# Phase-one batch pipeline: regrouped transposes and statistics matmuls, reordered factor scaling, a new gate on the input prefetch, and a finer split of the Chebyshev-table maximum

A Trainium2 kernel in raw Bass, reviewed for correctness before it was run.

## The reference

~~~python
import numpy as np
import jax
import jax.numpy as jnp
def _softmax(x, axis=-1):
    return jax.nn.softmax(x, axis=axis)
def _gelu(x):
    return jax.nn.gelu(x, approximate=True)
def _silu(x):
    return jax.nn.silu(x)
def _sigmoid(x):
    return jax.nn.sigmoid(x)
def _layernorm(x, axis=-1, eps=1e-5):
    m = jnp.mean(x, axis=axis, keepdims=True)
    v = jnp.var(x, axis=axis, keepdims=True)
    return (x - m) / jnp.sqrt(v + eps)
def _scatter_add(tgt, idx, src, axis=0):
    return tgt.at[idx].add(src)
def _segment_sum(src, seg, n):
    return jax.ops.segment_sum(src, seg, n)
kernel_name = 'mk_metaformer_d1_conv_nchw1024_568e23'
def setup_inputs(seed: int = 0):
    np.random.seed(seed)
    _w = jnp.asarray
    def _rec_inputs():
        import jax
        import jax.numpy as jnp
        _gk = jax.random.key(seed)
        x = -0.0005963 + 1.001 * jax.random.normal(jax.random.fold_in(_gk, 1), (16, 1024, 12, 16), jnp.float32)
        return x
    x = _rec_inputs()
    def _L0_conv_setup():
        import jax, jax.numpy as jnp
        import numpy as np
        B, N, T, F, K = (16, 1024, 12, 16, 3)
        key = jax.random.key(seed)
        ks = jax.random.split(key, 14)
        u = lambda k, shp: jax.random.uniform(k, shp, dtype=jnp.float32)
        x = jax.random.normal(ks[0], (B, N, T, F), dtype=jnp.float32)
        cheb = jax.random.normal(ks[1], (K, N, N), dtype=jnp.float32) * (1.0 / np.sqrt(N))
        return {'x': x, 't': 0, 'cheb': cheb, 'W1': u(ks[2], (T,)), 'W2': u(ks[3], (F, T)), 'W3': u(ks[4], (F,)), 'bs': u(ks[5], (1, N, N)), 'Vs': u(ks[6], (N, N)), 'U1': u(ks[7], (N,)), 'U2': u(ks[8], (F, N)), 'U3': u(ks[9], (F,)), 'be': u(ks[10], (1, T, T)), 'Ve': u(ks[11], (T, T)), 'Theta': u(ks[12], (K, F, F))}
    _L0_conv_all = _L0_conv_setup()
    _L0_conv_in = {k: v for k, v in _L0_conv_all.items() if k in ('cheb', 'W1', 'W2', 'W3', 'bs', 'Vs', 'U1', 'U2', 'U3', 'be', 'Ve', 'Theta', )}
    del _L0_conv_all
    def _L0_ffn_setup():
        import jax, jax.numpy as jnp
        import numpy as np
        B, S, D, E, R, TOP_K = (4, 4096, 1024, 10, 4, 2)
        SCALING = 1.0 / R
        key = jax.random.key(seed)
        ks = jax.random.split(key, 7)
        return {'x': jax.random.normal(ks[0], (B, S, D), dtype=jnp.float32), 'W_base': jax.random.normal(ks[1], (D, D), dtype=jnp.float32) * D ** (-0.5), 'b_base': jax.random.normal(ks[2], (D,), dtype=jnp.float32) * 0.02, 'gate_W': jax.random.normal(ks[3], (E, D), dtype=jnp.float32) * D ** (-0.5), 'gate_b': jax.random.normal(ks[4], (E,), dtype=jnp.float32) * 0.02, 'lora_down': jax.random.normal(ks[5], (E, R, D), dtype=jnp.float32) * D ** (-0.5), 'lora_up': jax.random.normal(ks[6], (E, D, R), dtype=jnp.float32) * R ** (-0.5)}
    _L0_ffn_all = _L0_ffn_setup()
    _L0_ffn_in = {k: v for k, v in _L0_ffn_all.items() if k in ('W_base', 'b_base', 'gate_W', 'gate_b', 'lora_down', 'lora_up', )}
    del _L0_ffn_all
    return {
        "x": x,
        "L0_conv_cheb": _L0_conv_in["cheb"],
        "L0_conv_W1": _L0_conv_in["W1"],
        "L0_conv_W2": _L0_conv_in["W2"],
        "L0_conv_W3": _L0_conv_in["W3"],
        "L0_conv_bs": _L0_conv_in["bs"],
        "L0_conv_Vs": _L0_conv_in["Vs"],
        "L0_conv_U1": _L0_conv_in["U1"],
        "L0_conv_U2": _L0_conv_in["U2"],
        "L0_conv_U3": _L0_conv_in["U3"],
        "L0_conv_be": _L0_conv_in["be"],
        "L0_conv_Ve": _L0_conv_in["Ve"],
        "L0_conv_Theta": _L0_conv_in["Theta"],
        "L0_ffn_W_base": _L0_ffn_in["W_base"],
        "L0_ffn_b_base": _L0_ffn_in["b_base"],
        "L0_ffn_gate_W": _L0_ffn_in["gate_W"],
        "L0_ffn_gate_b": _L0_ffn_in["gate_b"],
        "L0_ffn_lora_down": _L0_ffn_in["lora_down"],
        "L0_ffn_lora_up": _L0_ffn_in["lora_up"],
    }
def reference(x, L0_conv_cheb, L0_conv_W1, L0_conv_W2, L0_conv_W3, L0_conv_bs, L0_conv_Vs, L0_conv_U1, L0_conv_U2, L0_conv_U3, L0_conv_be, L0_conv_Ve, L0_conv_Theta, L0_ffn_W_base, L0_ffn_b_base, L0_ffn_gate_W, L0_ffn_gate_b, L0_ffn_lora_down, L0_ffn_lora_up):
    import jax
    import jax.numpy as jnp
    def _L0_conv_ref(x, t, cheb, W1, W2, W3, bs, Vs, U1, U2, U3, be, Ve, Theta):
        import jax, jax.numpy as jnp
        import numpy as np
        B, N, T, F, K = (16, 1024, 12, 16, 3)
        xp = jnp.transpose(x, (0, 1, 3, 2))
        lhs_t = jnp.einsum('bnft,n->btf', xp, U1) @ U2
        rhs_t = jnp.einsum('f,bnft->bnt', U3, xp)
        prod_t = jnp.einsum('btn,bnu->btu', lhs_t, rhs_t)
        E = jnp.einsum('tu,buv->btv', Ve, jax.nn.sigmoid(prod_t + be))
        E = jax.nn.softmax(E, axis=1)
        x_tat = jnp.einsum('bnft,btu->bnfu', xp, E)
        lhs_s = jnp.einsum('bnft,t->bnf', x_tat, W1) @ W2
        rhs_s = jnp.einsum('f,bnft->btn', W3, x_tat)
        prod_s = jnp.einsum('bnt,btm->bnm', lhs_s, rhs_s)
        S = jnp.einsum('nm,bmv->bnv', Vs, jax.nn.sigmoid(prod_s + bs))
        S = jax.nn.softmax(S, axis=1)
        rhs_c = jnp.einsum('kij,bij,bift->kbjft', cheb, S, x_tat)
        out = jax.nn.relu(jnp.einsum('kbjft,kfo->bjot', rhs_c, Theta))
        return jnp.transpose(out, (0, 1, 3, 2))
    def _L0_ffn_ref(x, W_base, b_base, gate_W, gate_b, lora_down, lora_up):
        import jax, jax.numpy as jnp
        import numpy as np
        B, S, D, E, R, TOP_K = (4, 4096, 1024, 10, 4, 2)
        SCALING = 1.0 / R
        base_out = jnp.einsum('bsd,od->bso', x, W_base) + b_base
        logits = jnp.einsum('bsd,ed->bse', x, gate_W) + gate_b
        top_vals, top_idx = jax.lax.top_k(logits, TOP_K)
        top_w = jax.nn.softmax(top_vals, axis=-1)
        weights = jnp.sum(top_w[..., None] * jax.nn.one_hot(top_idx, E, dtype=x.dtype), axis=-2)
        h = jnp.einsum('bsd,erd->bser', x, lora_down)
        h = h * weights[..., None]
        lora_out = jnp.einsum('bser,edr->bsd', h, lora_up) * SCALING
        return base_out + lora_out
    def _gn(v, G=32, eps=1e-5):
        B_, C_, H_, W_ = v.shape
        g = v.reshape(B_, G, C_ // G, H_, W_)
        m = jnp.mean(g, axis=(2, 3, 4), keepdims=True)
        s = jnp.var(g, axis=(2, 3, 4), keepdims=True)
        return ((g - m) / jnp.sqrt(s + eps)).reshape(v.shape)
    def _ln_c(v, eps=1e-6):
        m = jnp.mean(v, axis=1, keepdims=True)
        s = jnp.var(v, axis=1, keepdims=True)
        return (v - m) / jnp.sqrt(s + eps)
    def _ln_t(v, eps=1e-5):
        m = jnp.mean(v, axis=-1, keepdims=True)
        s = jnp.var(v, axis=-1, keepdims=True)
        return (v - m) / jnp.sqrt(s + eps)
    def _to_tokens(v):
        B_, C_, H_, W_ = v.shape
        return v.reshape(B_, C_, H_ * W_).transpose(0, 2, 1)
    def _from_tokens(t, like):
        B_, C_, H_, W_ = like.shape
        return t.transpose(0, 2, 1).reshape(B_, C_, H_, W_)
    x = x + _L0_conv_ref(_ln_c(x), 0, L0_conv_cheb, L0_conv_W1, L0_conv_W2, L0_conv_W3, L0_conv_bs, L0_conv_Vs, L0_conv_U1, L0_conv_U2, L0_conv_U3, L0_conv_be, L0_conv_Ve, L0_conv_Theta)
    t = _to_tokens(x)
    t = t + _L0_ffn_ref(_ln_t(t), L0_ffn_W_base, L0_ffn_b_base, L0_ffn_gate_W, L0_ffn_gate_b, L0_ffn_lora_down, L0_ffn_lora_up)
    x = _from_tokens(t, x)
    return x
_drawn_inputs = setup_inputs
def setup_inputs(seed=0):
    import zlib
    import numpy as np
    out = dict(_drawn_inputs(seed))
    spreads = {}
    factors = {'L0_conv_cheb': 2.684,
     'L0_conv_W1': 6.865,
     'L0_conv_W2': 4.019,
     'L0_conv_W3': 3.633,
     'L0_conv_bs': 23.052,
     'L0_conv_U1': 3.38,
     'L0_conv_U2': 3.192,
     'L0_conv_U3': 3.915,
     'L0_conv_be': 64.0,
     'L0_conv_Ve': 2.707,
     'L0_conv_Theta': 4.501,
     'L0_ffn_b_base': 3.974,
     'L0_ffn_gate_b': 4.118}
    for name, (base, spread) in spreads.items():
        noise = np.random.default_rng([zlib.crc32(name.encode()), seed]).standard_normal(out[name].shape)
        drawn = base * np.exp(spread * noise) if base else spread * noise
        out[name] = jnp.asarray(drawn.astype(out[name].dtype))
    for name, factor in factors.items():
        out[name] = (out[name] * factor).astype(out[name].dtype)
    return out
~~~

## The kernel before

This version passed the check below.

Parts that the change does not touch are left out, as marked.

~~~python
import concourse.bass as bass
from concourse import mybir
from contextlib import ExitStack
B, N, T, F, K = 16, 1024, 12, 16, 3
P = 128
NT = N // P
C = T * F
HC = C // 2
HT = T // 2
KC = K * C
EXP, RANK = 10, 4
GC = EXP + EXP * RANK
GP = 64
PAIRS = B // 2
TOK = 2 * C
TG = TOK // HC
X_UP, K_UP = 256.0, 256.0
Y_UP = 32.0
V_UP, SIG_UP = 4096.0, 16384.0
CH_UP = 8192.0
W_UP, Z_UP = 4096.0, 256.0
def metaformer_program(nc, a, out):
    f32, f16, i32, u32 = mybir.dt.float32, mybir.dt.float16, mybir.dt.int32, mybir.dt.uint32
    ALU, ACT, AX = mybir.AluOpType, mybir.ActivationFunctionType, mybir.AxisListType
    ABSMAX = bass.bass_isa.ReduceOp.absmax
    def wait(eng, sem, value):
        if not (isinstance(value, int) and value <= 0):
            eng.wait_ge(sem, value)
    y_d = nc.dram_tensor("y_scratch", (B, P, NT, 2, KC), f16).ap()
    lr_d = nc.dram_tensor("lr_scratch", (B, 48, 2, N), f16).ap()
    x2_d = nc.dram_tensor("x2_scratch", (B, N, C), f32).ap()
# ... lines 32 to 35 left out
    with root:
        def make(stack):
            def sb(name, shape, dt=f32):
                return stack.enter_context(nc.sbuf_tensor(name, shape, dt))
            def ps(name, shape, dt=f32):
                return stack.enter_context(nc.psum_tensor(name, shape, dt))
            def sem(name):
                return stack.enter_context(nc.semaphore(name))
# ... lines 44 to 57 left out
        NEWTON = 12
# ... lines 59 to 64 left out
        s_rootc = rsem("s_rootc")
        THETA, W1, W2, W3, VS, CHEB, WB, GD = range(8)
        mid = ExitStack()
        with mid:
            msb, mps, msem = make(mid)
            cheb = msb("cheb", [P, K, NT, N])
            vt = msb("vt_split", [P, 2, NT, N], f16)
            with ExitStack() as st:
                sb, ps, sem = make(st)
                amax = sb("amax", [P, 8])
                am_all = sb("am_all", [P, 8])
                vmax = sb("vmax", [P, NT])
                chmax = sb("chmax", [P, 8])
                wmax = sb("wmax", [P, 8])
                wstage = sb("wstage", [P, N])
                gstage = sb("gstage", [P, NT, GC])
                ua = sb("ua", [P, NT, 18])
                uas = sb("uas", [HC, 18])
                sel_t = sb("sel_t", [HC, 2, T])
                sel_u3 = sb("sel_u3", [HC, 2, T])
                sel_f = sb("sel_f", [HC, F])
                thr = sb("thr", [HC, K, F])
                w2r = sb("w2r", [HC, 48])
                w3r = sb("w3r", [HC, 1])
                iw = sb("iw", [T, 16])
# ... lines 90 to 129 left out
                p_e = ps("p_e", [P, 512])
                names = ("c uas uasc aA allA pA vs vmax aB allB pB cheb w chmax wmax aC gd allC pC vh vl cp nmean sq newt rs nmr v q qt qs dg rg rgs "
                         "prod zt tanh sg el emx eex erc et etr erep er kf klf kh kl klh kll tr xth xtl lr lrh lrl lrst y yh yl").split()
                s = {n: sem("s1_" + n) for n in names}
                s_x = [sem(f"s1_x{i}") for i in range(2)]
# ... lines 135 to 142 left out
                with nc.Block() as block:
                    @block.sync
                    def _(sp):
                        sp.dma_start(xf[:, 0], x_b[0]).then_inc(s_x[0], 16)
                        sp.dma_start(ua[:, :, :], a["ua"].rearrange("(t p) c -> p t c", p=P)).then_inc(s["c"], 16)
                        for dst, src in ((ident, "ident"), (lrm, "lrm"), (sel_t, "sel_t"), (sel_u3, "sel_u3"), (sel_f, "sel_f"),
                                         (thr, "thr"), (w2r, "w2r"), (w3r, "w3r"), (iw, "iw"), (be, "be"), (vet, "vet")):
                            d = dst[:, :, :] if len(dst.shape) == 3 else dst[:, :]
                            sp.dma_start(d, a[src]).then_inc(s["c"], 16)
                        sp.dma_start(xf[:, 1], x_b[1]).then_inc(s_x[1], 16)
                        def step(i, par, p, load):
                            if load:
                                sp.wait_ge(s["tr"], 4 * i)
                                sp.dma_start(xf[:, 1 - par], x_b[i + 1]).then_inc(s_x[1 - par], 16)
                            if p is not None:
                                for t in range(NT):
                                    sp.wait_ge(s["yl"], 8 * p + t + 1)
                                    sp.dma_start(y_d[p, :, t], yt[:, t % 4, :, :]).then_inc(s_yst[t % 4], 16)
                                    if t == 5:
                                        sp.wait_ge(s["lrl"], 2 * p + 2)
                                        for g in range(2):
                                            sp.dma_start(lr_d[p, :, g], lrt[64 * g:64 * g + 48, :]).then_inc(s["lrst"], 16)
                        step(1, 1, 0, True)
                        with sp.Fori(1, B // 2 - 1) as d:
                            step(2 * d, 0, 2 * d - 1, True)
                            step(2 * d + 1, 1, 2 * d, True)
                        step(B - 2, 0, B - 3, True)
                        step(B - 1, 1, B - 2, False)
                        step(None, 0, B - 1, False)
# ... lines 172 to 175 left out
                    def _(pool):
                        nc.gpsimd.memset(ones[:, :], 1.0 / N).then_inc(s_rootc, 1)
                        nc.gpsimd.memset(amax[:, :], 0.0).then_inc(s_rootc, 1)
                        nc.gpsimd.memset(klf[:, :, :], 0.0).then_inc(s_rootc, 1)
                        nc.gpsimd.memset(rg[:, :], 0.0).then_inc(s_rootc, 1)
                        nc.gpsimd.memset(sgt[:, :], 0.0).then_inc(s_rootc, 1)
                        pool.wait_ge(s["aA"], 4)
                        nc.gpsimd.partition_all_reduce(am_all[:, 0:4], amax[:, 0:4], P, ABSMAX).then_inc(s["allA"], 1)
                        pool.dma_start(cheb[:, 1], a["vst"].rearrange("(t p) n -> p t n", p=P)).then_inc(s["vs"], 16)
                        for k in (0, 2):
                            pool.dma_start(cheb[:, k], a["cheb"][:, k]).then_inc(s["cheb"], 16)
                        pool.dma_start(gstage[:, :, :], a["gt"].rearrange("(t p) e -> p t e", p=P)).then_inc(s["gd"], 16)
                        pool.dma_start(wstage[:, :], a["wt"][P:2 * P, :]).then_inc(s["w"], 16)
                        def x_low(i, par):
                            pool.wait_ge(s["xth"], 2 * i + 1)
# ... lines 191 to 198 left out
                        pool.wait_ge(s["aB"], 1)
                        nc.gpsimd.partition_all_reduce(am_all[:, VS:VS + 1], amax[:, VS:VS + 1], P, ABSMAX).then_inc(s["allB"], 1)
                        x_low(1, 1)
                        pool.wait_ge(s["vl"], NT)
                        pool.dma_start(cheb[:, 1], a["cheb"][:, 1]).then_inc(s["cheb"], 16)
                        with pool.Fori(1, B // 2 - 1) as d:
                            x_low(2 * d, 0)
                            x_low(2 * d + 1, 1)
                            pool.wait_ge(s["wmax"], d)
                            pool.dma_start(wstage[:, :], a["wt"].rearrange("(t p) o -> t p o", p=P)[d + 1]).then_inc(s["w"], 16)
                        x_low(B - 2, 0)
                        x_low(B - 1, 1)
                        pool.wait_ge(s["wmax"], NT - 1)
                        pool.dma_start(wstage[:, :], a["wt"][0:P, :]).then_inc(s["w"], 16)
                        pool.wait_ge(s["aC"], 3)
                        nc.gpsimd.partition_all_reduce(am_all[:, CHEB:8], amax[:, CHEB:8], P, ABSMAX).then_inc(s["allC"], 1)
                    @block.vector
                    def _(dve):
# ... lines 217 to 223 left out
                        def powers(link, lo, hi):
                            link(nc.vector.tensor_scalar(am_all[:, lo:hi], am_all[:, lo:hi], 1e-30, None, ALU.max))
                            link(nc.vector.tensor_scalar(p2[:, lo:hi].bitcast(u32), am_all[:, lo:hi].bitcast(u32), 0x7F800000,
                                                         None, ALU.bitwise_and))
                            link(nc.vector.reciprocal(rp2[:, lo:hi], p2[:, lo:hi]))
                        dve.wait_ge(s["c"], 16 * 12)
                        dve.wait_ge(s_rootc, 5)
                        nc.vector.tensor_reduce(amax[0:HC, THETA:THETA + 1], thr[:, :, :], AX.XY, ALU.max,
                                                apply_absolute_value=True).then_inc(s["aA"], 1)
                        nc.vector.tensor_copy(amax[0:T, W1:W1 + 1], iw[:, 12:13]).then_inc(s["aA"], 1)
                        nc.vector.tensor_reduce(amax[0:HC, W2:W2 + 1], w2r[:, :], AX.X, ALU.max,
                                                apply_absolute_value=True).then_inc(s["aA"], 1)
                        nc.vector.tensor_copy(amax[0:HC, W3:W3 + 1], w3r[:, :]).then_inc(s["aA"], 1)
                        dve.wait_ge(s["uas"], 1)
                        nc.vector.tensor_scalar(uas[:, :], p_s[0:HC, 0:18], float(N), None, ALU.mult).then_inc(s["uasc"], 1)
# ... lines 239 to 251 left out
                            dve.wait_ge(s["lrh"], 2 * p + h + 1)
                            wait(dve, s["lrst"], 32 * p)
                            nc.vector.scalar_tensor_tensor(lrt[:, 512 * h:512 * h + 512], p_t[0:112, h, :], 1.0 / (X_UP * K_UP),
                                                           mh[:, h, :], ALU.mult, ALU.subtract).then_inc(s["lrl"], 1)
                        def y_low(p, t):
                            if p is None:
                                return
                            dve.wait_ge(s["yh"], 8 * p + t + 1)
                            nc.vector.scalar_tensor_tensor(
                                yt[:, t % 4, 1, :].rearrange("p (h c) -> p h c", h=2), p_y[:, t % 2, :, 0:KC // 2],
                                Y_UP / (X_UP * K_UP), yt[:, t % 4, 0, :].rearrange("p (h c) -> p h c", h=2),
                                ALU.mult, ALU.subtract).then_inc(s["yl"], 1)
                        def tables(part, d):
                            if part == 1:
                                dve.wait_ge(s["cheb"], 16 * K)
                                nc.vector.tensor_reduce(chmax[:, bass.ts(d, 1)], cheb[:, :, :, :].rearrange("p k t j -> p (k t j)")
                                                        [:, bass.ts(d, K * NT * N // 8)], AX.X, ALU.max,
                                                        apply_absolute_value=True).then_inc(s["chmax"], 1)
                            else:
                                dve.wait_ge(s["w"], 16 * NT if isinstance(d, int) else 16 * d)
                                nc.vector.tensor_reduce(wmax[:, bass.ts(d, 1)], wstage[:, :], AX.X, ALU.max,
                                                        apply_absolute_value=True).then_inc(s["wmax"], 1)
                        def vs_max(lo, hi):
                            for t in range(lo, hi):
                                if t == 0:
                                    dve.wait_ge(s["vs"], 16)
                                nc.vector.tensor_reduce(vmax[:, t:t + 1], cheb[:, 1, t, :], AX.X, ALU.max,
                                                        apply_absolute_value=True).then_inc(s["vmax"], 1)
                        def vs_scale():
                            dve.wait_ge(s["vmax"], NT)
                            nc.vector.tensor_reduce(amax[:, VS:VS + 1], vmax[:, :], AX.X, ALU.max).then_inc(s["aB"], 1)
                            dve.wait_ge(s["allB"], 1)
                            link = linker(s["pB"])
                            powers(link, VS, VS + 1)
                            link(nc.vector.tensor_scalar(fac[:, 1:2], p2[:, VS:VS + 1], 1.0 / (V_UP * SIG_UP), None, ALU.mult))
                            link(nc.vector.tensor_scalar(fac[:, 4:5], rp2[:, VS:VS + 1], V_UP, None, ALU.mult))
                        def v_low(t):
                            dve.wait_ge(s["vh"], t + 1)
                            nc.vector.scalar_tensor_tensor(vt[:, 1, t, :], cheb[:, 1, t, :], fac[:, 4:5], vt[:, 0, t, :],
                                                           ALU.mult, ALU.subtract).then_inc(s["vl"], 1)
                        def factors(p, pp):
                            dve.wait_ge(s["erep"], p + 1)
                            nc.vector.tensor_copy(er[:, :, :], p_e[0:HC, 64:96].rearrange("p (h u) -> p h u", h=2)).then_inc(s["er"], 1)
# ... lines 295 to 311 left out
                            nc.vector.scalar_tensor_tensor(kx[:, pp, 1], kf[:, :, :, :, :].rearrange("p h k u o -> p h (k u o)"), K_UP,
                                                           kx[:, pp, 0], ALU.mult, ALU.subtract).then_inc(s["kl"], 1)
                        def step(i, par, p, d):
                            first = isinstance(i, int) and i == 0
                            second = isinstance(i, int) and i == 1
                            if p is not None:
                                factors(p, 1 - par)
                            if i is None:
                                lr_low(p, 0)
                                y_low(p, 0)
                                lr_low(p, 1)
                                y_low(p, 1)
                                tables(1, 0)
                                y_low(p, 2)
                                y_low(p, 3)
                                tables(0, 0)
                                for t in range(4, NT):
                                    y_low(p, t)
                                return
                            dve.wait_ge(s["q"], i + 1)
                            wait(dve, s["sq"], 2 * i)
                            nc.vector.tensor_scalar(nmean[:, :], p_s[0:HC, 0:P].rearrange("p (h c) -> p h c", h=2)[:, :, 17], -1.0 / N,
                                                    None, ALU.mult).then_inc(s["nmean"], 1)
                            if not first and not second:
                                tables(par, d)
                            dve.wait_ge(s["sq"], 2 * i + 2)
                            newton_rsqrt(dve, ss[:, :], 1.0 / N, nv[:, :], nb[:, :], ng[:, :], nh[:, :], s["newt"],
                                         NEWTON * i, 1e-6)
                            nc.vector.tensor_scalar(rs[:, :], ng[:, :], X_UP, None, ALU.mult).then_inc(s["rs"], 1)
                            dve.wait_ge(s["nmean"], i + 1)
                            for h in range(2):
                                nc.vector.scalar_tensor_tensor(qt[:, h, :], uas[:, :], nmean[:, h:h + 1], p_s[0:HC, 64 * h:64 * h + 18],
                                                               ALU.mult, ALU.add).then_inc(s["qt"], 1)
                            dve.wait_ge(s["rs"], i + 1)
                            nc.vector.tensor_tensor(nmr[:, :], nmean[:, :], rs[:, :], ALU.mult).then_inc(s["nmr"], 1)
                            y_low(p, 0)
                            dve.wait_ge(s["qt"], 2 * i + 2)
# ... lines 349 to 354 left out
                            y_low(p, 1)
                            if first:
                                vs_max(0, 4)
                            dve.wait_ge(s["rg"], i + 1)
                            wait(dve, s["prod"], i)
                            nc.vector.tensor_copy(rg[:, 0:32].rearrange("p (a t) -> p a t", a=2)[:, :, 0:T],
                                                  p_e[0:F, 0:32].rearrange("p (a t) -> p a t", a=2)[:, :, 0:T]).then_inc(s["rgs"], 1)
                            y_low(p, 2)
                            dve.wait_ge(s["prod"], i + 1)
                            wait(dve, s["tanh"], i)
                            nc.vector.tensor_tensor(zt[:, :], p_e[0:T, 32:32 + T], be[:, :], ALU.add).then_inc(s["zt"], 1)
                            y_low(p, 3)
                            if first:
                                vs_max(4, NT)
                            dve.wait_ge(s["tanh"], i + 1)
                            wait(dve, s["el"], i)
                            nc.vector.tensor_scalar(sgt[:, 0:T], tht[:, :], 0.5, 0.5, ALU.mult, ALU.add).then_inc(s["sg"], 1)
                            y_low(p, 4)
                            lr_low(p, 0)
                            dve.wait_ge(s["el"], i + 1)
                            wait(dve, s["eex"], i)
                            nc.vector.tensor_reduce(emx[:, :], p_e[0:T, 48:48 + T], AX.X, ALU.max, negate=True).then_inc(s["emx"], 1)
                            if first:
                                vs_scale()
                            dve.wait_ge(s["eex"], i + 1)
                            nc.vector.reciprocal(erc[:, :], esm[:, :]).then_inc(s["erc"], 1)
                            y_low(p, 5)
                            dve.wait_ge(s["erc"], i + 1)
                            nc.vector.tensor_scalar(et[:, :], eex[:, :], erc[:, 0:1], None, ALU.mult).then_inc(s["et"], 1)
                            lr_low(p, 1)
                            dve.wait_ge(s["et"], i + 1)
                            wait(dve, s["erep"], i)
                            nc.vector.tensor_copy(etr[:, :, :, :].rearrange("p h t f -> p (h t) f"),
                                                  et[:, :].unsqueeze(2).broadcast_to([T, T, F])).then_inc(s["etr"], 1)
                            y_low(p, 6)
                            y_low(p, 7)
                            if second:
                                for t in range(NT):
                                    v_low(t)
                        batch_steps(dve, step)
                        dve.wait_ge(s["gd"], 16)
                        nc.vector.tensor_reduce(amax[:, GD:GD + 1], gstage[:, :, :], AX.XY, ALU.max, apply_absolute_value=True).then_inc(s["aC"], 1)
                        dve.wait_ge(s["chmax"], 8)
                        nc.vector.tensor_reduce(amax[:, CHEB:CHEB + 1], chmax[:, :], AX.X, ALU.max).then_inc(s["aC"], 1)
                        dve.wait_ge(s["wmax"], 8)
                        nc.vector.tensor_reduce(amax[:, WB:WB + 1], wmax[:, :], AX.X, ALU.max).then_inc(s["aC"], 1)
                        dve.wait_ge(s["allC"], 1)
                        link = linker(s["pC"])
                        powers(link, CHEB, 8)
                        link(nc.vector.tensor_scalar(fac[:, 2:3], rp2[:, CHEB:CHEB + 1], CH_UP, None, ALU.mult))
                        link(nc.vector.scalar_tensor_tensor(fac[:, 3:4], p2[:, CHEB:CHEB + 1], 1.0 / (CH_UP * Y_UP),
                                                            p2[:, THETA:THETA + 1], ALU.mult, ALU.mult))
                    @block.scalar
                    def _(act):
                        def lr_high(p, h):
                            if p is None:
# ... lines 411 to 425 left out
                        def x_copy(i, r):
                            act.wait_ge(s["tr"], 4 * i + r + 1)
                            h, q = r // 2, r % 2
                            nc.scalar.activation(xr[:, h, 512 * q:512 * q + 512], p_t[0:HC, q, :],
                                                 ACT.Copy).then_inc(s["cp"], 1)
                        def factors(p, pp):
                            act.wait_ge(s["klf"], 3 * p + 3)
                            nc.scalar.activation(kl[:, pp, 0], klf[:, :, :], ACT.Copy, scale=K_UP).then_inc(s["klh"], 1)
# ... lines 434 to 436 left out
                        def step(i, par, p, d):
                            if i is None:
                                factors(p, 1 - par)
                                lr_high(p, 0)
                                y_high(p, 0)
                                lr_high(p, 1)
                                for t in range(1, NT):
                                    y_high(p, t)
                                return
                            wait(act, s["xtl"], 2 * i - 1)
                            x_copy(i, 0)
                            x_copy(i, 1)
                            if p is not None:
                                factors(p, 1 - par)
                            wait(act, s["xtl"], 2 * i)
                            x_copy(i, 2)
                            x_copy(i, 3)
                            act.wait_ge(s["cp"], 4 * i + 4)
                            act.wait_ge(s["nmean"], i + 1)
                            for h in range(2):
                                wait(act, s["sq"], 2 * i + h)
                                nc.scalar.activation(junk[:, :], xr[:, h, :], ACT.Square, bias=nmean[:, h:h + 1],
                                                     accum_out=ss[:, h:h + 1]).then_inc(s["sq"], 1)
                            y_high(p, 0)
                            y_high(p, 1)
                            act.wait_ge(s["nmr"], i + 1)
                            wait(act, s["y"], 8 * (i - 1))
                            x_high(par, 0)
                            y_high(p, 2)
                            y_high(p, 3)
# ... lines 467 to 479 left out
                            y_high(p, 7)
                            if isinstance(i, int) and i == 1:
                                act.wait_ge(s["pB"], 5)
                                for t in range(NT):
                                    nc.scalar.activation(vt[:, 0, t, :], cheb[:, 1, t, :], ACT.Copy, scale=fac[:, 4:5]).then_inc(s["vh"], 1)
                        act.wait_ge(s["pA"], 10)
                        batch_steps(act, step)
                    @block.tensor
                    def _(pe):
# ... lines 489 to 509 left out
                        def transposes(i, par, r):
# ... lines 511 to 513 left out
                            for t in range(4):
                                last = nc.tensor.transpose(p_t[0:HC, q, t * P:(t + 1) * P],
                                                           xf[:, par, 4 * q + t, h * HC:(h + 1) * HC], ident[:, :])
                            last.then_inc(s["tr"], 1)
                        def replicate(p):
                            pe.wait_ge(s["etr"], p + 1)
                            for h in range(2):
                                last = nc.tensor.matmul(p_e[0:HC, 64 + 16 * h:64 + 16 * h + 16],
                                                        etr[:, h].rearrange("p t f -> p (t f)"), iw[:, :], start=True, stop=True)
                            last.then_inc(s["erep"], 1)
                        def step(i, par, p, d):
                            pp = 1 - par
                            if i is not None:
                                if isinstance(i, int):
                                    pe.wait_ge(s_x[par], 16 * (i // 2) + 16)
                                else:
                                    pe.wait_ge(s_x[par], 16 * d + 16)
                                if p is not None:
                                    wait(pe, s["lrl"], 2 * p)
                                transposes(i, par, 0)
                                transposes(i, par, 1)
                            if p is not None:
                                replicate(p)
                            if i is not None:
                                wait(pe, s["qt"], 2 * i)
                                for h in range(2):
                                    for t in range(NT):
                                        last = nc.tensor.matmul(p_s[0:HC, 64 * h:64 * h + 18], xf[:, par, t, h * HC:(h + 1) * HC], ua[:, t, :],
                                                                start=(t == 0), stop=(t == NT - 1))
                                last.then_inc(s["q"], 1)
                                transposes(i, par, 2)
                                transposes(i, par, 3)
                            if p is not None:
                                pe.wait_ge(s["kll"], p + 1)
                                pe.wait_ge(s["xtl"], 2 * p + 2)
                                if i is not None:
                                    pe.wait_ge(s["cp"], 4 * i + 3)
                                lr(p, pp, 0)
                                if i is not None:
                                    pe.wait_ge(s["cp"], 4 * i + 4)
                                lr(p, pp, 1)
                                pe.wait_ge(s["kl"], p + 1)
                            for t in range(3):
                                y(p, pp, t)
# ... lines 558 to 566 left out
                            if i is not None:
                                pe.wait_ge(s["rgs"], i + 1)
                                nc.tensor.matmul(p_e[0:64, 32:32 + T], rg[:, 16:80], rg[:, 0:T], start=True, stop=True).then_inc(s["prod"], 1)
                            y(p, pp, 4)
                            if i is not None:
                                pe.wait_ge(s["sg"], i + 1)
                                nc.tensor.matmul(p_e[0:64, 48:48 + T], sgt[:, :], vet[:, :], start=True, stop=True).then_inc(s["el"], 1)
                            for t in range(5, NT):
                                y(p, pp, t)
# ... lines 576 to 583 left out
            with ExitStack() as st:
# ... lines 585 to 639 left out
                with nc.Block() as block:
                    @block.sync
                    def _(sp):
# ... lines 643 to 649 left out
                        def begin():
# ... lines 651 to 653 left out
                            load_bs(1)
                        def slot(b, j, first, last):
                            more = not (isinstance(b, int) and b == B - 1 and j + 2 >= NT)
                            if more:
                                wait(sp, s_z, 16 * b + 2 * j + 2)
                                load_bs(j + 2)
                            if not (isinstance(b, int) and b == 0 and j < 2):
                                if j >= 2:
                                    store(b, j - 2)
# ... lines 663 to 678 left out
                    def _(pool):
# ... lines 680 to 682 left out
                        def add(b, j):
# ... lines 684 to 686 left out
                            nc.gpsimd.tensor_tensor(x2t[:, j % 2], conv[:, j % 2], xres[:, j % 2], ALU.add).then_inc(s_x2, 1)
                        def slot(b, j, first, last):
                            if not last:
                                sig_low(b + (j + 1) // NT, (j + 1) % NT)
# ... lines 691 to 695 left out
                    def _(dve):
# ... lines 697 to 721 left out
                        def row_max(b, j):
                            n = 8 * b + j
                            wait(dve, s_logit, n + 1)
                            wait(dve, s_nmax, n - 1)
                            nc.vector.tensor_reduce(mx[:, j % 2:j % 2 + 1], p_b[:, :], AX.X, ALU.max, negate=True).then_inc(s_max, 1)
                            wait(dve, s_max, n + 1)
                            wait(dve, s_exp, n - 1)
                            nc.vector.tensor_scalar(nmx[:, j % 2:j % 2 + 1], mx[:, j % 2:j % 2 + 1], fac[:, 1:2], None,
                                                    ALU.mult).then_inc(s_nmax, 1)
                        def row_scale(b, j):
# ... lines 732 to 736 left out
                            nc.vector.tensor_scalar(oscale[:, j % 2:j % 2 + 1], rden[:, j % 2:j % 2 + 1], fac[:, 3:4], None,
                                                    ALU.mult).then_inc(s_osc, 1)
                        def slot(b, j, first, last):
                            if not last:
                                add_bs(b + (j + 1) // NT, (j + 1) % NT)
# ... lines 742 to 749 left out
                    def _(act):
# ... lines 751 to 773 left out
                        def relu(b, j):
# ... lines 775 to 778 left out
                            nc.scalar.activation(conv[:, j % 2], p_d[:, j % 2, 0:C], ACT.Relu,
                                                 scale=oscale[:, j % 2:j % 2 + 1]).then_inc(s_relu, 1)
                        def slot(b, j, first, last):
                            pb, pj = b - (j == 0), (j - 1) % NT
                            if not last:
# ... lines 784 to 802 left out
                    def _(pe):
# ... lines 804 to 831 left out
                        def convolve(b, j, by_k=False):
# ... lines 833 to 846 left out
                            last.then_inc(s_conv, 1)
                        def slot(b, j, first, last):
                            pb, pj = b - (j == 0), (j - 1) % NT
                            if not last:
# ... lines 851 to 859 left out
        with ExitStack() as st:
# ... lines 861 to 906 left out
            def z_part(g, h):
                n = 2 if isinstance(g, int) and g == 0 else NT // 2
                return n * h, n * h + n
            def pairs(eng, step, first):
                first()
                step(0, 0, None)
# ... lines 913 to 917 left out
            with nc.Block() as block:
# ... lines 919 to 974 left out
                def _(dve):
# ... lines 976 to 995 left out
                    def step(g, par, pg):
                        peeled = isinstance(g, int) and g == 0
                        if g is not None:
                            dve.wait_ge(s_x3[par], 16 * NT * ((g - par) // 2) + 16 * NT if isinstance(g, int) else 8 * NT * (g - par) + 16 * NT)
                            wait(dve, s["mean"], g)
                            nc.vector.tensor_reduce(sums3[:, :], x3[:, par].rearrange("p t c -> p c t"), AX.X, ALU.add).then_inc(s["sum"], 1)
                        if pg is not None:
                            dve.wait_ge(s["gate"], pg + 1)
# ... lines 1004 to 1007 left out
                            for q in range(TG):
                                nc.vector.max(top[:, q], gl[:, q, 0:EXP]).then_inc(s["top"], 1)
                            wait(dve, s["ex2"], pg)
                            dve.wait_ge(s["top"], 4 * pg + 4)
# ... lines 1012 to 1052 left out
                        wait(dve, s["var"], g)
                        nc.vector.tensor_reduce(sqs3[:, :], sq3[:, :, :].rearrange("p t c -> p c t"), AX.X, ALU.add).then_inc(s["sqs"], 1)
                        dve.wait_ge(s["var"], g + 1)
                        newton_rsqrt(dve, p_m[:, 0:TOK], 1.0, nv3[:, :], nb3[:, :], ng3[:, :], nh3[:, :], s["newt"], NEWTON * g, 1e-5)
# ... lines 1057 to 1067 left out
                def _(act):
# ... lines 1069 to 1076 left out
                    def step(g, par, pg):
# ... lines 1078 to 1082 left out
                        def z_high(h):
                            act.wait_ge(s["z"], 2 * g + h + 1 if not peeled else 2)
                            if peeled:
                                act.wait_ge(s["z0"], 1)
# ... lines 1087 to 1114 left out
                def _(pe):
                    def step(g, par, pg):
# ... lines 1117 to 1130 left out
                        def lora(t):
                            nc.tensor.matmul(p_o[:, t % 4, 0:TOK], upt[:, t * P:(t + 1) * P], hwt[:, :], start=False,
                                             stop=True).then_inc(s["o"], 1)
                        if pg is not None:
                            if isinstance(pg, int) and pg == 0:
# ... lines 1136 to 1141 left out
                        if g is not None:
                            pe.wait_ge(s["sum"], g + 1)
                            nc.tensor.matmul(p_m[:, 0:TOK], ones[:, :], sums3[:, :], start=True, stop=True).then_inc(s["mean"], 1)
                        if pg is not None:
                            base(1)
# ... lines 1147 to 1156 left out
                        if g is not None:
                            pe.wait_ge(s["sqs"], g + 1)
                            pe.wait_ge(s["xc"], g + 1)
                            nc.tensor.matmul(p_m[:, 0:TOK], ones[:, :], sqs3[:, :], start=True, stop=True).then_inc(s["var"], 1)
                        if pg is not None:
                            lora(3)
# ... lines 1163 to 1167 left out
def kernel(**inputs):
# ... lines 1169 to 1178 left out
    lay = {
# ... lines 1180 to 1186 left out
        "sel_f": np.tile(np.eye(F, dtype=f4), (HT, 1)),
        "thr": np.tile(g["Theta"].transpose(1, 0, 2), (HT, 1, 1)),
        "w2r": np.tile(W2t, (HT, 4)),
        "w3r": np.tile(g["W3"][:, None], (HT, 1)),
# ... lines 1191 to 1200 left out
        "gb": np.tile(g["gate_b"], (HC, 1)),
        "iota": np.tile(np.arange(EXP, dtype=f4), (HC, 1)),
# ... lines 1203 to 1205 left out
    for name, v in lay.items():
        v = np.ascontiguousarray(v)
        arrays["in_" + name] = v
        aps[name] = nc.dram_tensor("in_" + name, v.shape, _mybir.dt.from_np(v.dtype), kind="ExternalInput").ap()
    out = nc.dram_tensor("out_0", (B, N, T, F), _mybir.dt.from_np(np.dtype(f4)), kind="ExternalOutput").ap()
# ... lines 1211 to 1214 left out
~~~

## The change

The change evens out the work that is interleaved into each batch step of phase one. The tensor engine issues all four transpose groups before the `p_s` statistics matmuls. The scalar engine finishes its four PSUM copies before it scales the factors, and the `xf` prefetch is gated on the matmul group that now ends the use of the buffer. The maximum of `cheb` is taken in 24 row-tile reductions of 1024 elements, spread over even and odd steps, instead of eight long ones.

~~~diff
--- before.py
+++ after.py
@@ -73,9 +73,9 @@
                 sb, ps, sem = make(st)
                 amax = sb("amax", [P, 8])
                 am_all = sb("am_all", [P, 8])
                 vmax = sb("vmax", [P, NT])
-                chmax = sb("chmax", [P, 8])
+                chmax = sb("chmax", [P, K, NT])
                 wmax = sb("wmax", [P, 8])
                 wstage = sb("wstage", [P, N])
                 gstage = sb("gstage", [P, NT, GC])
                 ua = sb("ua", [P, NT, 18])
@@ -151,9 +151,9 @@
                             sp.dma_start(d, a[src]).then_inc(s["c"], 16)
                         sp.dma_start(xf[:, 1], x_b[1]).then_inc(s_x[1], 16)
                         def step(i, par, p, load):
                             if load:
-                                sp.wait_ge(s["tr"], 4 * i)
+                                sp.wait_ge(s["q"], i)
                                 sp.dma_start(xf[:, 1 - par], x_b[i + 1]).then_inc(s_x[1 - par], 16)
                             if p is not None:
                                 for t in range(NT):
                                     sp.wait_ge(s["yl"], 8 * p + t + 1)
@@ -260,18 +260,16 @@
                             nc.vector.scalar_tensor_tensor(
                                 yt[:, t % 4, 1, :].rearrange("p (h c) -> p h c", h=2), p_y[:, t % 2, :, 0:KC // 2],
                                 Y_UP / (X_UP * K_UP), yt[:, t % 4, 0, :].rearrange("p (h c) -> p h c", h=2),
                                 ALU.mult, ALU.subtract).then_inc(s["yl"], 1)
-                        def tables(part, d):
-                            if part == 1:
-                                dve.wait_ge(s["cheb"], 16 * K)
-                                nc.vector.tensor_reduce(chmax[:, bass.ts(d, 1)], cheb[:, :, :, :].rearrange("p k t j -> p (k t j)")
-                                                        [:, bass.ts(d, K * NT * N // 8)], AX.X, ALU.max,
-                                                        apply_absolute_value=True).then_inc(s["chmax"], 1)
-                            else:
-                                dve.wait_ge(s["w"], 16 * NT if isinstance(d, int) else 16 * d)
-                                nc.vector.tensor_reduce(wmax[:, bass.ts(d, 1)], wstage[:, :], AX.X, ALU.max,
-                                                        apply_absolute_value=True).then_inc(s["wmax"], 1)
+                        def cheb_max(k, d):
+                            dve.wait_ge(s["cheb"], 16 * K)
+                            nc.vector.tensor_reduce(chmax[:, k, bass.ts(d, 1)], cheb[:, k, bass.ts(d, 1), :].rearrange("p a n -> p (a n)"),
+                                                    AX.X, ALU.max, apply_absolute_value=True).then_inc(s["chmax"], 1)
+                        def w_max(d):
+                            dve.wait_ge(s["w"], 16 * NT if isinstance(d, int) else 16 * d)
+                            nc.vector.tensor_reduce(wmax[:, bass.ts(d, 1)], wstage[:, :], AX.X, ALU.max,
+                                                    apply_absolute_value=True).then_inc(s["wmax"], 1)
                         def vs_max(lo, hi):
                             for t in range(lo, hi):
                                 if t == 0:
                                     dve.wait_ge(s["vs"], 16)
@@ -320,21 +318,26 @@
                                 lr_low(p, 0)
                                 y_low(p, 0)
                                 lr_low(p, 1)
                                 y_low(p, 1)
-                                tables(1, 0)
+                                w_max(0)
+                                cheb_max(0, 0)
                                 y_low(p, 2)
                                 y_low(p, 3)
-                                tables(0, 0)
+                                cheb_max(1, 0)
+                                cheb_max(2, 0)
                                 for t in range(4, NT):
                                     y_low(p, t)
                                 return
                             dve.wait_ge(s["q"], i + 1)
                             wait(dve, s["sq"], 2 * i)
                             nc.vector.tensor_scalar(nmean[:, :], p_s[0:HC, 0:P].rearrange("p (h c) -> p h c", h=2)[:, :, 17], -1.0 / N,
                                                     None, ALU.mult).then_inc(s["nmean"], 1)
-                            if not first and not second:
-                                tables(par, d)
+                            later = not first and not second
+                            if later and par == 0:
+                                w_max(d)
+                            elif later:
+                                cheb_max(1, d)
                             dve.wait_ge(s["sq"], 2 * i + 2)
                             newton_rsqrt(dve, ss[:, :], 1.0 / N, nv[:, :], nb[:, :], ng[:, :], nh[:, :], s["newt"],
                                          NEWTON * i, 1e-6)
                             nc.vector.tensor_scalar(rs[:, :], ng[:, :], X_UP, None, ALU.mult).then_inc(s["rs"], 1)
@@ -369,8 +372,10 @@
                             dve.wait_ge(s["tanh"], i + 1)
                             wait(dve, s["el"], i)
                             nc.vector.tensor_scalar(sgt[:, 0:T], tht[:, :], 0.5, 0.5, ALU.mult, ALU.add).then_inc(s["sg"], 1)
                             y_low(p, 4)
+                            if later:
+                                cheb_max(2 * par, d)
                             lr_low(p, 0)
                             dve.wait_ge(s["el"], i + 1)
                             wait(dve, s["eex"], i)
                             nc.vector.tensor_reduce(emx[:, :], p_e[0:T, 48:48 + T], AX.X, ALU.max, negate=True).then_inc(s["emx"], 1)
@@ -393,10 +398,10 @@
                                     v_low(t)
                         batch_steps(dve, step)
                         dve.wait_ge(s["gd"], 16)
                         nc.vector.tensor_reduce(amax[:, GD:GD + 1], gstage[:, :, :], AX.XY, ALU.max, apply_absolute_value=True).then_inc(s["aC"], 1)
-                        dve.wait_ge(s["chmax"], 8)
-                        nc.vector.tensor_reduce(amax[:, CHEB:CHEB + 1], chmax[:, :], AX.X, ALU.max).then_inc(s["aC"], 1)
+                        dve.wait_ge(s["chmax"], K * NT)
+                        nc.vector.tensor_reduce(amax[:, CHEB:CHEB + 1], chmax[:, :, :], AX.XY, ALU.max).then_inc(s["aC"], 1)
                         dve.wait_ge(s["wmax"], 8)
                         nc.vector.tensor_reduce(amax[:, WB:WB + 1], wmax[:, :], AX.X, ALU.max).then_inc(s["aC"], 1)
                         dve.wait_ge(s["allC"], 1)
                         link = linker(s["pC"])
@@ -445,13 +450,13 @@
                                 return
                             wait(act, s["xtl"], 2 * i - 1)
                             x_copy(i, 0)
                             x_copy(i, 1)
-                            if p is not None:
-                                factors(p, 1 - par)
                             wait(act, s["xtl"], 2 * i)
                             x_copy(i, 2)
                             x_copy(i, 3)
+                            if p is not None:
+                                factors(p, 1 - par)
                             act.wait_ge(s["cp"], 4 * i + 4)
                             act.wait_ge(s["nmean"], i + 1)
                             for h in range(2):
                                 wait(act, s["sq"], 2 * i + h)
@@ -534,16 +539,16 @@
                                 transposes(i, par, 1)
                             if p is not None:
                                 replicate(p)
                             if i is not None:
+                                transposes(i, par, 2)
+                                transposes(i, par, 3)
                                 wait(pe, s["qt"], 2 * i)
                                 for h in range(2):
                                     for t in range(NT):
                                         last = nc.tensor.matmul(p_s[0:HC, 64 * h:64 * h + 18], xf[:, par, t, h * HC:(h + 1) * HC], ua[:, t, :],
                                                                 start=(t == 0), stop=(t == NT - 1))
                                 last.then_inc(s["q"], 1)
-                                transposes(i, par, 2)
-                                transposes(i, par, 3)
                             if p is not None:
                                 pe.wait_ge(s["kll"], p + 1)
                                 pe.wait_ge(s["xtl"], 2 * p + 2)
                                 if i is not None:
~~~

## The check

The check is the build for the chip, then a run in the instruction-level simulator with its race detector on. The run must end, and the outputs must be finite and agree with the reference within bounds. The ways it can end:

A. it passes
B. a data race: two accesses to the same memory (SBUF, PSUM or DRAM) that nothing orders, a PSUM bank conflict among them
C. a semaphore race: a wait that different increments can meet, or an increment or clear that is not ordered with a wait and can change what the wait sees
D. deadlock or hang: instructions wait on each other for ever, whether the build finds the cycle, the simulator stops, or the run times out
E. NaN or inf turns up in an output or on the way
F. wrong values: finite, but they differ from the reference by more than the check allows
G. a read of memory that was never written or still holds another tile's data, or an access out of bounds
H. the build refuses the kernel: no space, an operand or instruction that the hardware rules do not allow, or a check of the builder such as low-precision accumulation
I. the chip stops the program with an error

## The review, before the run

**`xf` reuse (highest risk).** SP step i overwrites `xf[:, 1 - par]`, which batch i-1 used. Its readers are the four transpose groups and the 16 matmuls into `p_s`. The matmuls now come last, and `last.then_inc(s["q"], 1)` sits on the final one, once per batch. `sp.wait_ge(s["q"], i)` therefore means batch i-1 has finished, transposes included, because matmuls complete in program order (the Trainium skill, "TensorE: Matmul & The Clock Gate"). Keeping `tr >= 4*i` would have been wrong; the gate moved with the order. At i=1, `q >= 1` comes from PE step 0. At i=14, `q >= 14` means batch 13 is done. Steps 1 to 14 all match.

**`p_t` banks.** The r order is still 0, 1, 2, 3, so `tr` still reaches `4*i + r + 1` for each `x_copy`. Groups 2 and 3 reuse the banks of groups 0 and 1; their guard is inside `transposes` (elided) and moves with the call. The previous `lr` data is covered by `wait(pe, s["lrl"], 2 * p)` before group 0. The next `lr` still waits for `cp` at `4*i + 3` and `4*i + 4`.

**`p_s` bank.** `wait(pe, s["qt"], 2 * i)` still stands directly before the matmuls. DVE reads `nmean` and then both `qt` halves of batch i-1 before that count is met. Groups 2 and 3 now run ahead of this wait, but they touch only `p_t`.

**`xr` overwrite.** `x_copy(i, 2)` and `x_copy(i, 3)` can run earlier, but `wait(act, s["xtl"], 2 * i)` still precedes them. That count closes Pool's reads of batch i-1, and those follow `xth` and the earlier squares.

**Deadlock from moving ACT `factors`.** DVE `factors(p)` needs the ACT outputs. ACT now first needs `tr = 4*i + 4`. PE reaches that after the load of x, `lrl >= 2*p`, `etr >= p+1` for `replicate`, and `cp` from `x_copy` 0 and 1. All of the DVE events there belong to step i-1. The q matmuls need only the previous `qt`. PE waits for `kll` after the transposes, and ACT waits for `nmean` after `factors`. There is no cycle.

**`kl` and `kx` reuse.** ACT writes slot `pp` after a later `tr` than before, so PE's reads for p-2 are long finished. PE still waits for `kll` and `kl`.

**`cheb` availability.** The first `cheb_max(0, 1)` now falls in step 2 instead of step 3 and waits for `16 * K = 48`. The third load is issued after `vl >= NT`, which DVE reaches at the end of step 1. Pool issues it before `x_low(2, 0)`, so DVE waits only for the DMA. The Vs data in `cheb[:, 1]` is no longer needed by then.

**Counts.** For d=1..7, even steps do k=0, and odd steps do k=1 and k=2: 21 reductions. The drain step does three at d=0: 24 in all, equal to `K * NT`. Every `chmax` cell is written once, so the final `AX.XY` reduction reads no unwritten memory. `aC` still receives three increments.

**`wstage`.** `w_max(d)` stays at the same place in even steps and sees `16*d`. `w_max(0)` waits for 128; Pool issues that load after `wmax >= 7`, already reached in step 14. Earlier placement in the drain step creates no cycle.

**Shapes and numerics.** `cheb[:, k, bass.ts(d, 1), :]` is [P, 1, 1024]. It merges to [P, 1024] because the strides agree, and reduces to [P, 1]. The maximum of absolute values is the same whatever the partition. `chmax` grows by 64 bytes per partition.

**Least trusted place.** `cheb_max` calls `rearrange` on an access pattern whose offset is a loop register, where the old code rearranged first and sliced afterwards. The merge concerns only dimensions and strides, with a unit dimension, so it should build. SBUF headroom cannot be seen in full.

Chances: A 90%, B 3%, C 1%, D 2%, E 0.5%, F 0.5%, G 0.5%, H 2%, I 0.5%.

Forecast: A

## The result

The version passed the check.

## Which parts matter

Each of these was run through the same check:

- the change without its part at lines 77 to 77 (from `chmax = sb("chmax", [P, 8])`) of the kernel before: was refused by the build ("IndexError: too many indices for AP: access pattern is 2-dimensional, but 3 were indexed /   line 399, in _: batch_steps(dve, step) /   line 140, in batch_steps: step(2 * d, 0, 2 * d - 1, d)")
- the change without its part at lines 373 to 398 (from `lr_low(p, 0)`) of the kernel before: was refused by the build ("AssertionError: tensor_reduce output free size mismatch: expected 3 elements per partition for axis=X, but output has 1 elements. Input shape: (128, 3, 8), output shape: (128, 1) /   line 1214, in kernel: metaformer_program(nc, aps, out) /   line 215, in metaformer_program: @block.vector")

## Why

The version passed. The two runs with a part left out bear only on the shape of `chmax`; everything on ordering below is read from the code.

**`xf` prefetch.** On PE the code order is now four transpose groups, then the 16 matmuls into `p_s`. The last of these matmuls carries `last.then_inc(s["q"], 1)`, once per batch. SP's `sp.wait_ge(s["q"], i)` in step i therefore needs the last reader of batch i-1 before `xf[:, 1 - par]` is overwritten. PE completes matmuls in order, as the Trainium skill states in "TensorE: Matmul & The Clock Gate". In the old order the transposes came last, so `tr` at `4 * i` was the right gate. With the new order and the old gate, the DMA could land while matmuls still read the buffer (not run).

**`p_s` and `p_t`.** `wait(pe, s["qt"], 2 * i)` moved together with the matmuls and still stands before them, so both `qt` reads of the previous batch are finished. Groups 2 and 3 write only `p_t`. Their `tr` numbering is unchanged, so `act.wait_ge(s["tr"], 4 * i + r + 1)` in `x_copy` still counts correctly.

**No cycle from moving ACT's `factors`.** In PE's code, `transposes(i, par, 3)` comes first, then the q matmuls, then `pe.wait_ge(s["kll"], p + 1)`. In ACT's code, `x_copy(i, 3)` comes first, then `factors`, then the wait for `nmean`. ACT waits for `tr` before `factors`, and PE gives that `tr` before it waits for `kll`. Had the `kll` wait stood ahead of the last transposes, PE would apparently have waited for factors that ACT could not yet scale (not run; the lines that produce `kll` are left out).

**Counts.** For d = 1 to 7, `cheb_max(2 * par, d)` covers k = 0 in the even step and k = 2 in the odd one, and `cheb_max(1, d)` covers k = 1 in the odd one. That makes 21 reductions. The drain adds three with d = 0, giving `K * NT` = 24 increments and 24 written cells. A final wait left at 8 would no longer cover all 24 increments (not run).

**Table loads.** `cheb_max` waits for `16 * K` = 48, the full total of the three table DMAs. The third is issued after `pool.wait_ge(s["vl"], NT)`, and DVE completes that count in step 1. The first `cheb_max` is in step 2, so the wait can be met. `w_max(0)` waits for 128. Pool issues that last load after `wmax` reaches 7, which `w_max(7)` gives in step 14.

**Shape coupling.** With `chmax` left at `[P, 8]`, the build stops with "too many indices for AP: access pattern is 2-dimensional, but 3 were indexed", inside `batch_steps`. With the part from line 373 to 398 left out, the final reduction is again over `AX.X`. The build then refuses: "expected 3 elements per partition for axis=X, but output has 1 elements". The declaration, the writers and the final `AX.XY` reduction must therefore change together.

**Not settled.** No run isolates the `q` gate, the PE order or the ACT order. Both partial runs stopped in the build, so they say nothing about counts or races. The first lines of `transposes` and the body of `batch_steps` are left out above. Whether the change saves time is not shown.

## On a chip

The pass covers the build and the simulator with its race detector; no run on a chip is shown. The `q` gate rests on matmuls completing in program order, which the skill page on TensorE reports, and the `cheb` wait rests on taking the full total of three DMAs, which agrees with the DMA page's rule about full increments. Speed on the chip is open: nothing shown.

## The review in hindsight

The forecast was right. The deciding step was to ask which instruction now reads `xf` last: the matmuls come after the transposes, so "Keeping `tr >= 4*i` would have been wrong; the gate moved with the order." The second was the count of 21 + 3 reductions against `K * NT`, together with the observation that every `chmax` cell is written once.

The place it trusted least, the `rearrange` on an access pattern whose offset is a loop register, built without complaint. The deadlock paragraph compared where PE and ACT stand in code order, and that comparison covers the `tr` and `kll` waits around the moved `factors`. For the guard of groups 2 and 3 the review relied on lines inside `transposes` that are left out, and it said so; the pass is consistent with that.

## What to carry to other kernels

When the last reader of a buffer changes within an engine's program, check that the gate for refilling the buffer counts the new last reader and that its value still matches once per trip. When work is split into more pieces, recount increments against the final wait and check that every cell of the result is written. Change the shape of a partial-result tile together with its writers and its final reduction: here the build refused the change with the declaration left out, and again with the part that holds the final reduction left out. When a block moves behind a wait on one engine, compare code order on the other engine to see that it gives the awaited count before it needs the block.
